# A change to a kernel

A Trainium2 kernel in raw Bass. Each change is traced through the code before it is run; then its result is given, and at the end why.

## The inputs

From the reference program:

~~~python
kernel_name = 'mk_gnn_ffn_d1_gnn_r32_7790d2'
~~~

The reference program's inputs, by name, type and shape:

~~~text
x: float32 [3125, 256]
src: int32 [50000]
dst: int32 [50000]
edge_attr_4: float32 [50000, 4]
edge_attr_8: float32 [50000, 8]
node_vec1: float32 [3125, 1]
L0_gnn_W_sc0: float32 [64, 64]
L0_gnn_W_sc1: float32 [64, 64]
L0_gnn_W_lin1_0: float32 [64, 64]
L0_gnn_W_lin1_1: float32 [64, 64]
L0_gnn_fc_w0: float32 [8, 64]
L0_gnn_fc_w1: float32 [64, 256]
L0_gnn_W_lin2_0: float32 [128, 64]
L0_gnn_W_lin2_1: float32 [128, 64]
L0_ffn_Wr: float32 [256, 8]
L0_ffn_W1s: float32 [256, 1024]
L0_ffn_b1s: float32 [1024]
L0_ffn_W2s: float32 [1024, 256]
L0_ffn_b2s: float32 [256]
L0_ffn_W1p: float32 [8, 256, 1024]
L0_ffn_b1p: float32 [8, 1024]
L0_ffn_W2p: float32 [8, 1024, 256]
L0_ffn_b2p: float32 [8, 256]
~~~

## The kernel

This version passes the check below. Parts that the changes do not touch are left out, as marked.

~~~python
from contextlib import ExitStack
import numpy as np
import concourse.bass as bass
from concourse import mybir
ALU = mybir.AluOpType
ACT = mybir.ActivationFunctionType
F32 = mybir.dt.float32
F32R = mybir.dt.float32r
I32 = mybir.dt.int32
AX_X = mybir.AxisListType.X
P = 128
NODES, FEAT, EDGES = 3125, 256, 50000
MUL, NB, RN, NUM_NEIGH = 64, 8, 64, 16.0
HID, EXPERTS = 1024, 8
EPS = 1e-5
NT = -(-NODES // P)
NPAD = NT * P
# ... lines 18 to 24 left out
TOK = 256
SUB = TOK // P
LEAST = 3
TILES = 2 * NPAD // TOK + 2 + LEAST * (EXPERTS - 2)
PIECES = 8
PLACES = (TILES + 2) * SUB
SLOTS = P * PLACES
KC = FEAT // P
FC = HID // P
SH = GROUP * P
SHH = SH // 2
WW = KC * HID + FC * FEAT
# ... lines 37 to 44 left out
def gnn_moe_kernel(nc, x, src_t, dst_t, dst_w, sh_t, ele_t, z_t, w_sc0, w_sc1, w_l0, w_l1, fc0, fc1, w_20, w_21,
# ... lines 46 to 55 left out
    with ExitStack() as whole:
# ... lines 57 to 62 left out
        counts_i = keep("counts_i", [1, 2 * EXPERTS + 1], I32)
        pos_i = keep("pos_i", [P, NT, 2], I32)
        meta_i = keep("meta_i", [P, NT, 2, 2], I32)
        logits = keep("logits", [P, NT, EXPERTS])
# ... lines 67 to 69 left out
        b1_sb = keep("x_b1", [P, EXPERTS + 1, FC])
# ... lines 71 to 95 left out
def chain_of(eng, sem):
    done = [0]
    def link(ins):
        done[0] += 1
        ins.then_inc(sem, 1)
        eng.wait_ge(sem, done[0])
    return link
def node_block(nc, v):
# ... lines 104 to 113 left out
    with ExitStack() as ctx:
# ... lines 115 to 229 left out
        def _(dve):
# ... lines 231 to 263 left out
            with dve.Fori(0, NG - 1) as h:
# ... lines 265 to 273 left out
            link(nc.vector.scalar_tensor_tensor(out=far[:], in0=first_block[:], scalar=-float(HALF),
                                                in1=span_all[:, :, 1], op0=ALU.mult, op1=ALU.add))
# ... lines 276 to 279 left out
            link(nc.vector.tensor_scalar(rounds[:], rounds[:], 1.0, None, ALU.add))
            link(nc.vector.tensor_copy(rounds_i[:], rounds[0:1, :]))
        @block.scalar
        def _(act):
# ... lines 284 to 310 left out
            def group(h, q, more):
# ... lines 312 to 320 left out
                first = act.snap(g * GROUP) if more else g * GROUP
                act.wait_ge(h_ready, (g + 1) * GROUP)
                act.dma_start(h_tab.rearrange("(t p) f -> p t f", p=P)[:, at(first, GROUP), :],
                              x_sb[:, at(first, GROUP), :]).then_inc(h_out, 16)
# ... lines 325 to 329 left out
            with act.Fori(0, NG // 2) as h:
# ... lines 331 to 335 left out
        def _(pe):
# ... lines 337 to 364 left out
            with pe.Fori(0, NG // 2) as h:
# ... lines 366 to 368 left out
def edge_block(nc, v):
# ... lines 370 to 373 left out
    with ExitStack() as ctx:
# ... lines 375 to 411 left out
        def _(sp):
# ... lines 413 to 417 left out
            with sp.Fori(0, R) as r:
                with sp.Fori(0, T // 2) as k:
# ... lines 420 to 431 left out
        def _(pool):
# ... lines 433 to 438 left out
            with pool.Fori(0, R) as r:
                with pool.Fori(0, T // 2) as k:
# ... lines 441 to 456 left out
        def _(act):
# ... lines 458 to 474 left out
            with act.Fori(0, R) as r:
# ... lines 476 to 478 left out
                with act.Fori(0, T // 2 - 1) as k:
# ... lines 480 to 484 left out
        def _(dve):
# ... lines 486 to 519 left out
            def add_y(r, j, p):
# ... lines 521 to 524 left out
                for lo, tile in ((0, low_tile), (HALF, high_tile)):
                    acc = y_sb[lo:lo + HALF, at(tile), :, :].rearrange("p o a u -> p (o a u)")
                    ins = nc.vector.tensor_tensor(acc, acc, psY[p][lo:lo + HALF, :], ALU.add)
                ins.then_inc(y_done, 1)
            with dve.Fori(0, R) as r:
# ... lines 530 to 536 left out
                step(nc.vector.scalar_tensor_tensor(out=key[:], in0=wb, scalar=-float(HALF), in1=dst_all[:],
                                                    op0=ALU.mult, op1=ALU.add))
                step(nc.vector.tensor_scalar(outside[:], key[:], 0.0, 1000.0, ALU.is_lt, ALU.mult))
                step(nc.vector.tensor_scalar(key[:], key[:], float(P), 1000.0, ALU.is_ge, ALU.mult))
                step(nc.vector.tensor_tensor(key[:], key[:], outside[:], ALU.add))
                step(nc.vector.tensor_tensor(key[:], key[:], residue[:], ALU.add))
                step(nc.vector.tensor_scalar(row_t[:], window[0:1, :], 1.0, 2.0 * NT, ALU.add, ALU.min))
# ... lines 544 to 548 left out
                step(nc.vector.tensor_scalar(window[:], window[:], 2.0, None, ALU.add))
# ... lines 550 to 560 left out
                with dve.Fori(0, T // 2 - 2) as k:
# ... lines 562 to 578 left out
        def _(pe):
# ... lines 580 to 609 left out
            with pe.Fori(0, R) as r:
# ... lines 611 to 613 left out
                with pe.Fori(0, T // 2 - 1) as k:
# ... lines 615 to 622 left out
def update_block(nc, v):
# ... lines 624 to 628 left out
    with ExitStack() as ctx:
# ... lines 630 to 636 left out
        wr = sb("u_wr", [P, KC, EXPERTS])
# ... lines 638 to 649 left out
        scoresT = sb("u_scoresT", [EXPERTS, 2, P])
# ... lines 651 to 670 left out
        def _(sp):
# ... lines 672 to 686 left out
            def store_rows(g, first):
                sp.wait_ge(xn_done, (g + 1) * GROUP)
                for src, dst in ((x_sb[:, at(first, GROUP), :], xnew_d), (xn[:], xn_d)):
                    sp.dma_start(dst[0:NPAD, :].rearrange("(t p) f -> p t f", p=P)[:, at(first, GROUP), :], src
# ... lines 691 to 700 left out
            with sp.Fori(0, NG // 2) as h:
                for q in range(2):
                    first = sp.snap((h * 2 + q + 1) * GROUP)
                    first_col = sp.snap((h * 2 + q) * SH)
                    store_cols(h * 2 + q, q, first_col)
                    store_rows(h * 2 + q + 1, first)
            sp.wait_ge(b1_in, 16)
        @block.gpsimd
        def _(pool):
            with pool.Fori(0, NG) as g:
# ... lines 711 to 715 left out
        def _(dve):
# ... lines 717 to 721 left out
            def graph_result(g, q, j):
                t = g * GROUP + j
                dve.wait_ge(mixed, t + 1 + 2)
                nc.vector.scalar_tensor_tensor(
                    out=gnn[:, j, :], in0=psO[(q + j) % 2][:, 0:FEAT], scalar=zo[:, at(t)],
                    in1=s_sb[:, at(t), :].rearrange("p o f -> p (o f)"), op0=ALU.mult, op1=ALU.add
                ).then_inc(gnn_done, 1)
            def residual(g, j):
# ... lines 730 to 734 left out
                nc.vector.tensor_tensor(row[:, 0:MUL], row[:, 0:MUL], gnn[:, j, 0:MUL], ALU.add)
                cols = row[:, MUL:].rearrange("p (u c) -> p u c", c=3)
                nc.vector.tensor_tensor(cols, cols, gnn[:, j, MUL:].rearrange("p (c u) -> p u c", c=3),
                                        ALU.add).then_inc(x_done, 1)
# ... lines 739 to 780 left out
            with dve.Fori(0, NG // 2) as h:
# ... lines 782 to 788 left out
        def _(act):
# ... lines 790 to 810 left out
            def copy_scores(g, q, j):
# ... lines 812 to 814 left out
                nc.scalar.activation(scoresT[:, i, :], psX[i][0:EXPERTS, FEAT:FEAT + P], ACT.Copy
                                     ).then_inc(scores_ready, 1)
            def copy_logits(g, q):
                act.wait_ge(scores_turned, (g + 1) * GROUP + 2)
                nc.scalar.activation(logits[:, at(g * GROUP, GROUP), :].rearrange("p j e -> p (j e)"),
                                     psL[q][:, 0:GROUP * EXPERTS], ACT.Copy).then_inc(logits_done, 1)
# ... lines 821 to 827 left out
            with act.Fori(0, NG // 2) as h:
# ... lines 829 to 849 left out
        def _(pe):
# ... lines 851 to 877 left out
            def score(g, q, j):
                t, i = g * GROUP + j, (q + j) % 2
                pe.wait_ge(xT_ready, t + 1 + 2)
                for k in range(KC):
                    ins = nc.tensor.matmul(psX[i][0:EXPERTS, FEAT:FEAT + P], wr[:, k, :], xT[:, i, k, :],
                                           start=(k == 0), stop=(k == KC - 1))
                ins.then_inc(scored, 1)
            def turn_scores(g, q, j):
# ... lines 886 to 890 left out
                nc.tensor.transpose(psL[q][:, EXPERTS * j:EXPERTS * (j + 1)], scoresT[:, i, :],
                                    ident[0:EXPERTS, 0:EXPERTS]).then_inc(scores_turned, 1)
# ... lines 893 to 909 left out
            with pe.Fori(0, NG // 2) as h:
# ... lines 911 to 922 left out
def route_steps(nc, v, sb, dve, link, psR, psT):
    logits, pos_i, meta_i, counts_i = v["logits"], v["pos_i"], v["meta_i"], v["counts_i"]
    E = EXPERTS
# ... lines 926 to 958 left out
    def softmax():
        dve.wait_ge(v["exp_done"], 1)
        link(nc.vector.tensor_reduce(total[:], expd[:], AX_X, ALU.add))
# ... lines 962 to 968 left out
    def best_expert(k):
        link(nc.vector.tensor_reduce(pick[:], same[:], AX_X, ALU.max))
        link(nc.vector.tensor_tensor(hot[k][:], falling[:].unsqueeze(1).to_broadcast(TALL), wide(pick[:]), ALU.is_equal))
        if k == 0:
            link(nc.vector.scalar_tensor_tensor(out=rest[:], in0=hot[0][:], scalar=-4.0, in1=gate[:],
                                                op0=ALU.mult, op1=ALU.add))
    def choose():
        link(nc.vector.tensor_tensor(chosen[:], hot[0][:], hot[1][:], ALU.add))
        dve.sem_inc(v["chosen_done"], 1)
        link(nc.vector.tensor_tensor(total[:], best[0][:], best[1][:], ALU.add))
# ... lines 979 to 988 left out
    def doubling(n):
        old, new, d = running[n % 2], running[1 - n % 2], 2 ** n
        nc.vector.tensor_copy(new[:, 0:d, :], old[:, 0:d, :])
        link(nc.vector.tensor_tensor(new[:, d:, :], old[:, d:, :], old[:, 0:NT - d, :], ALU.add))
    def tiles_needed():
        link(nc.vector.tensor_scalar(need[:], run[:, NT - 1, :], float(TOK - 1), None, ALU.add))
# ... lines 995 to 998 left out
    def first_tiles():
        link(nc.vector.tensor_copy(ends[0][:], need[:]))
        at_, d = 0, 1
        while d < E:
            a, b = ends[at_], ends[1 - at_]
            nc.vector.tensor_copy(b[:, 0:d], a[:, 0:d])
            link(nc.vector.tensor_tensor(b[:, d:], a[:, d:], a[:, 0:E - d], ALU.add))
# ... lines 1006 to 1011 left out
    def slots():
        link(nc.vector.tensor_tensor(slot[:], run[:], per_tile[:], ALU.subtract))
        link(nc.vector.tensor_tensor(slot[:], slot[:], rank[:], ALU.add))
        link(nc.vector.scalar_tensor_tensor(out=slot[:], in0=start[:].unsqueeze(1).to_broadcast(TALL),
                                            scalar=float(TOK), in1=slot[:], op0=ALU.mult, op1=ALU.add))
    def place():
        for k in range(2):
            link(nc.vector.tensor_tensor(mine[:], slot[:], hot[k][:], ALU.mult))
            link(nc.vector.tensor_reduce(pos[:, :, k], mine[:], AX_X, ALU.add))
# ... lines 1021 to 1025 left out
        link(nc.vector.scalar_tensor_tensor(out=pos[:], in0=row[:], scalar=float(PLACES), in1=pos[:],
                                            op0=ALU.mult, op1=ALU.add))
# ... lines 1028 to 1034 left out
def load_w2(eng, raw, w2, e, sem):
    eng.dma_start(raw[:, KC * HID:].rearrange("p (k f) -> p k f", k=FC),
                  w2[at(e)].rearrange("o (k p) f -> p (o k) f", p=P)).then_inc(sem, 16)
def expert_blocks(nc, v):
    with ExitStack() as ctx:
# ... lines 1040 to 1043 left out
        b2_sb = sb("x_b2", [P, EXPERTS + 1, FEAT])
        slot_rows = sb("x_slot_rows", [P, SUB, FEAT])
        slot_index = sb("x_slot_index", [P, SUB], I32)
        meta_all = sb("x_meta_all", [P, TILES + 2, SUB, 2], I32)
# ... lines 1048 to 1062 left out
def down_product(nc, ps, hhi, hlo, whi, wlo, f):
    for n, (h, w) in enumerate(((hhi, whi), (hhi, wlo), (hlo, whi))):
        ins = nc.tensor.matmul(ps, h, w2_part(w, f), start=(f == 0 and n == 0), stop=(f == FC - 1 and n == 2))
    return ins
def shared_block(nc, v):
# ... lines 1068 to 1070 left out
    with ExitStack() as ctx:
# ... lines 1072 to 1080 left out
        hhi = sb("s_hhi", [P, FC, SH], F32R)
        hlo = sb("s_hlo", [P, FC, SH], F32R)
        biased = sb("s_biased", [P, 2, FEAT])
        ob = sb("s_ob", [P, GROUP, FEAT])
        TALL = [P, NT, EXPERTS]
        falling = sb("r_falling", [P, EXPERTS])
# ... lines 1087 to 1108 left out
        UP = 2 * FC
        @block.sync
        def _(sp):
# ... lines 1112 to 1121 left out
            sp.dma_start(b2_sb[:], v["b2"].rearrange("(o e) f -> o e f", o=1).to_broadcast([P, EXPERTS + 1, FEAT])
# ... lines 1123 to 1133 left out
            with sp.Fori(1, NG - 1) as h:
# ... lines 1135 to 1149 left out
        def _(pool):
            pool.iota(falling[:], [[-1, EXPERTS]], base=EXPERTS, channel_multiplier=0,
# ... lines 1152 to 1176 left out
        def _(act):
# ... lines 1178 to 1198 left out
            with act.Fori(0, NG - 1) as h:
# ... lines 1200 to 1207 left out
        def _(dve):
# ... lines 1209 to 1222 left out
            def output(g, j):
                t = g * GROUP + j
                dve.wait_ge(down_done, t + 1 + GROUP)
                nc.vector.tensor_tensor(biased[:, j % 2, :], psB[j % 2][:, 0:FEAT], b2_sb[:, 0, :], ALU.add
                                        ).then_inc(biased_done, 1)
                dve.wait_ge(biased_done, t + 1)
                nc.vector.tensor_tensor(ob[:, j, :], biased[:, j % 2, :], xnew[:, j, :], ALU.add
                                        ).then_inc(ob_done, 1)
# ... lines 1231 to 1250 left out
            for j in range(GROUP):
# ... lines 1252 to 1264 left out
                output(0, j)
            place()
            with dve.Fori(0, NG - 1) as h:
# ... lines 1268 to 1271 left out
                output(g, 0)
# ... lines 1273 to 1276 left out
                for j in range(1, GROUP):
                    output(g, j)
# ... lines 1279 to 1281 left out
        def _(pe):
# ... lines 1283 to 1289 left out
            def down(g, j):
                t = g * GROUP + j
                pe.wait_ge(ob_done, t + 1 if j == 0 else t)
                for f in range(FC):
# ... lines 1294 to 1298 left out
            def count():
                pe.wait_ge(chosen_done, 1)
                flat = chosen[:].rearrange("p t e -> p (t e)")
                nc.tensor.matmul(psR[:, 0:NT * EXPERTS], v["earlier"][:], flat, start=True, stop=True)
                nc.tensor.matmul(psT[:, 0:NT * EXPERTS], v["ones"][:], flat, start=True, stop=True).then_inc(counted, 1)
# ... lines 1304 to 1308 left out
            with pe.Fori(0, NG - 1) as h:
# ... lines 1310 to 1315 left out
def gather_rows(nc, pool, v, s):
    index, rows, meta_all = v["slot_index"], v["slot_rows"], v["meta_all"]
    for m in range(SUB):
        ins = pool.tensor_copy(index[:, m:m + 1], meta_all[:, at(s), m, 0:1].rearrange("p o c -> p (o c)"))
    ins.then_inc(v["index_set"], 1)
    pool.wait_ge(v["index_set"], s + 1)
    pool.sem_inc(v["gather_go"], 1)
    for m in range(SUB):
        pool.indirect_dma_start(
            out=rows[:, m, :], out_offset=None, in_=v["xn_d"],
            in_offset=bass.IndirectOffsetOnAxis(ap=index[:, m:m + 1], axis=0)).then_inc(v["rows_in"], 16)
def routed_block(nc, v):
    raw, whi, wlo, b1_sb, b2_sb = v["raw"], v["whi"], v["wlo"], v["b1_sb"], v["b2_sb"]
    w1, w2, out, ident, counts_i = (v[k] for k in ("w1", "w2", "out", "ident", "counts_i"))
    rows, meta_all = v["slot_rows"], v["meta_all"]
    with ExitStack() as ctx:
        def sb(name, shape, dt=F32):
            return ctx.enter_context(nc.sbuf_tensor(name, shape, dt))
        def pb(name):
            return ctx.enter_context(nc.psum_tensor(name, [P, 512], F32))
        def sem(name):
            return ctx.enter_context(nc.semaphore(name))
        index = [sb(f"q_index{m}", [P, 1], I32) for m in range(SUB)]
        xhi = sb("q_xhi", [P, 2, KC, TOK], F32R)
        xlo = sb("q_xlo", [P, 2, KC, TOK], F32R)
        hf = [sb(f"q_hf{i}", [P, TOK]) for i in range(FC)]
        hhi = sb("q_hhi", [P, FC, TOK], F32R)
        hlo = sb("q_hlo", [P, FC, TOK], F32R)
        biased = sb("q_biased", [P, SUB, FEAT])
        ob = [sb(f"q_ob{m}", [P, FEAT]) for m in range(SUB)]
        psA = [pb(f"q_psA{i}") for i in range(4)]
        psB = ctx.enter_context(nc.psum_tensor("q_psB", [P, 2, 512 // FEAT, FEAT], F32))
        psX = pb("q_psX")
        rows_in, w1_in, w2_in = v["rows_in"], v["w1_in"], v["w2_in"]
        added, add_go, ob_free = sem("q_added"), sem("q_add_go"), sem("q_ob_free")
        begun, turned, split_go = sem("q_begun"), sem("q_turned"), sem("q_split_go")
        xhi_done, xlo_done = sem("q_xhi_done"), sem("q_xlo_done")
        w1_hi, w1_lo, w2_hi, w2_lo = sem("q_w1_hi"), sem("q_w1_lo"), sem("q_w2_hi"), sem("q_w2_lo")
        up_done, gelu_done, hhi_done, hlo_done = sem("q_up_done"), sem("q_gelu_done"), sem("q_hhi_done"), sem("q_hlo_done")
        down_done, biased_done, ob_done = sem("q_down_done"), sem("q_biased_done"), sem("q_ob_done")
        block = ctx.enter_context(nc.Block())
        HALF_W = PIECES // 2
        def within(value, most=TILES - 1):
            return nc.s_assert_within(value, 0, most, skip_runtime_bounds_check_because=
                                      "the experts' tiles add up to TILES at most")
        def extent(eng, e):
            n = eng.value_load(counts_i[0:1, e:e + 1], min_val=LEAST, max_val=TILES)
            first = eng.value_load(counts_i[0:1, EXPERTS + e:EXPERTS + e + 1], min_val=LEAST * e, max_val=TILES - LEAST)
            return n, first
        def further(eng, n, first, tile):
            with eng.Fori(2, n) as i:
                tile(within(first + i))
        def piece(w, part, n):
            width = WW // PIECES
            return w[:, (part * HALF_W + n) * width:(part * HALF_W + n + 1) * width]
        @block.sync
        def _(sp):
            for e in range(3, EXPERTS + 1):
                sp.wait_ge(w1_lo, (e - 2) * HALF_W)
                load_w1(sp, raw, w1, e, w1_in)
                sp.wait_ge(w2_lo, (e - 2) * HALF_W)
                load_w2(sp, raw, w2, e, w2_in)
        @block.gpsimd
        def _(pool):
            pool.sem_inc(ob_free, 3 * SUB)
            def add(d, m):
                pool.wait_ge(ob_done, d * SUB + m + 1 + 2 * SUB)
                pool.sem_inc(add_go, 1)
                pool.indirect_dma_start(
                    out=out, out_offset=bass.IndirectOffsetOnAxis(ap=index[m][:], axis=0),
                    in_=ob[m][:], in_offset=None, compute_op=ALU.add).then_inc(added, 16)
            def landed(d, m):
                pool.wait_ge(added, (d * SUB + m + 1) * 16)
                pool.sem_inc(ob_free, 1)
            def rows_of(s):
                pool.wait_ge(turned, s)
                gather_rows(nc, pool, v, s)
            all_but_two = pool.value_load(counts_i[0:1, 2 * EXPERTS:2 * EXPERTS + 1], min_val=LEAST * EXPERTS - 2,
                                          max_val=TILES - 2)
            for s in range(1, 4):
                rows_of(s)
            rows_of(4)
            pool.wait_ge(v["o_out"], 16 * NG)
            add(0, 0)
            landed(0, 0)
            add(0, 1)
            with pool.Fori(1, all_but_two) as d:
                rows_of(within(d + 4, TILES + 1))
                landed(d - 1, 1)
                add(d, 0)
                landed(d, 0)
                add(d, 1)
            for d in range(2):
                landed(all_but_two + (d - 1), 1)
                add(all_but_two + d, 0)
                landed(all_but_two + d, 0)
                add(all_but_two + d, 1)
            landed(all_but_two + 1, 1)
            pool.wait_ge(rows_in, (all_but_two + 4) * SUB * 16)
        @block.scalar
        def _(act):
            act.sem_inc(gelu_done, 4)
            def columns(s):
                side = act.snap(s % 2)
                act.wait_ge(turned, s + 1)
                act.wait_ge(xlo_done, s + 1)
                nc.scalar.activation(xhi[:, at(side), :, :].rearrange("p o k n -> p (o k n)"), psX[:, 0:KC * TOK], ACT.Copy
                                     ).then_inc(xhi_done, 1)
            def tile(s, e, after=None):
                for f in range(FC):
                    act.wait_ge(up_done, s * FC + f + 1)
                    act.wait_ge(hlo_done, s * FC + f + 1)
                    nc.scalar.activation(hf[f][:], psA[f % 4][:, 0:TOK], ACT.Gelu, bias=b1_sb[:, e + 1, f:f + 1]
                                         ).then_inc(gelu_done, 1)
                    if f == 1:
                        columns(s + 1)
                    if after is not None and f < HALF_W:
                        after(f)
            columns(0)
            for e in range(EXPERTS):
                n, first = extent(act, e)
                def split_w2(i, e=e, first=first):
                    if i == 0:
                        act.wait_ge(down_done, first + 1)
                        act.wait_ge(w2_in, 16 * e)
                    nc.scalar.activation(piece(whi[(e + 1) % 2], 1, i), piece(raw, 1, i), ACT.Copy).then_inc(w2_hi, 1)
                def split_w1(i, e=e):
                    if i == 0:
                        act.wait_ge(w1_in, 16 * (e + 1))
                    nc.scalar.activation(piece(whi[e % 2], 0, i), piece(raw, 0, i), ACT.Copy).then_inc(w1_hi, 1)
                tile(first, e, split_w2 if e > 0 else None)
                tile(within(first + 1), e, split_w1 if e + 1 < EXPERTS else None)
                act.sem_inc(begun, 1)
                further(act, n, first, lambda s, e=e: tile(s, e))
        @block.vector
        def _(dve):
            dve.sem_inc(hlo_done, FC)
            dve.sem_inc(ob_done, 2 * SUB)
            dve.sem_inc(biased_done, 2 * SUB)
            dve.sem_inc(xlo_done, 1)
            def split_x(s):
                side = dve.snap(s % 2)
                dve.wait_ge(xhi_done, s + 1)
                nc.vector.tensor_tensor(xlo[:, at(side), :, :].rearrange("p o k n -> p (o k n)"), psX[:, 0:KC * TOK],
                                        xhi[:, at(side), :, :].rearrange("p o k n -> p (o k n)").bitcast(F32),
                                        ALU.subtract).then_inc(xlo_done, 1)
            def high(s, f):
                dve.wait_ge(gelu_done, s * FC + f + 1 + 4)
                nc.vector.tensor_copy(hhi[:, f, :], hf[f][:]).then_inc(hhi_done, 1)
            def low(s, f):
                dve.wait_ge(hhi_done, s * FC + f + 1)
                nc.vector.tensor_tensor(hlo[:, f, :], hf[f][:], hhi[:, f, :].bitcast(F32), ALU.subtract
                                        ).then_inc(hlo_done, 1)
            def output(s, e):
                side = dve.snap(s % 2)
                done = within(s - 2)
                dve.wait_ge(ob_free, s * SUB + SUB)
                dve.wait_ge(down_done, s + 1)
                for m in range(SUB):
                    nc.vector.tensor_copy(index[m][:], meta_all[:, at(done), m, 0:1].rearrange("p o c -> p (o c)"))
                    nc.vector.tensor_tensor(biased[:, m, :], psB[:, at(side), m, :].rearrange("p o f -> p (o f)"),
                                            b2_sb[:, e + 1, :], ALU.add).then_inc(biased_done, 1)
                for m in range(SUB):
                    dve.wait_ge(biased_done, s * SUB + m + 1)
# ... lines 1480 to 1486 stand in the diff
                        high(s, f + 1)
# ... lines 1488 to 1493 stand in the diff
                        after(f)
            split_x(0)
            for e in range(EXPERTS):
                n, first = extent(dve, e)
                def split_w2(i, e=e):
                    dve.wait_ge(w2_hi, (e - 1) * HALF_W + i + 1)
                    w = (e + 1) % 2
                    nc.vector.tensor_tensor(piece(wlo[w], 1, i), piece(raw, 1, i), piece(whi[w], 1, i).bitcast(F32),
                                            ALU.subtract).then_inc(w2_lo, 1)
                def split_w1(i, e=e):
                    dve.wait_ge(w1_hi, e * HALF_W + i + 1)
                    w = e % 2
# ... lines 1506 to 1516 stand in the diff
            def turn(s):
                pe.wait_ge(rows_in, (s + 1) * SUB * 16)
                pe.wait_ge(xlo_done, s + 1)
                for k in range(KC):
                    for m in range(SUB):
                        ins = nc.tensor.transpose(psX[:, TOK * k + P * m:TOK * k + P * m + P],
                                                  rows[:, m, P * k:P * k + P],
                                                  ident[:])
                ins.then_inc(turned, 1)
            def down(s, e, f, side, fresh=False):
                h = e % 2
                if fresh and f % 2 == 0:
                    pe.wait_ge(w2_lo, (e - 1) * HALF_W + f // 2 + 1)
                    pe.sem_inc(begun, 1)
                pe.wait_ge(hlo_done, s * FC + f + 1 + FC)
                if f == 0:
                    pe.wait_ge(ob_done, s * SUB + SUB)
                for m in range(SUB):
                    for k, (a, w) in enumerate(((hhi, whi[1 - h]), (hhi, wlo[1 - h]), (hlo, whi[1 - h]))):
                        ins = nc.tensor.matmul(psB[:, at(side), m, :].rearrange("p o f -> p (o f)"),
                                               a[:, f, P * m:P * m + P], w2_part(w, f),
                                               start=(f == 0 and m == 0 and k == 0), stop=(f == FC - 1 and k == 2),
                                               skip_group_check=True)
                if f == FC - 1:
                    ins.then_inc(down_done, 1)
            def tile(s, e, done=None, fresh=False, apart=False):
                h = e % 2
                side = pe.snap(s % 2)
                if done is not None:
                    done_side = pe.snap(done[0] % 2)
                if apart:
                    for f in range(FC):
                        down(*done, f, done_side)
                for f in range(FC):
                    if done is not None and not apart:
                        down(*done, f, done_side, fresh)
                    if f == 0:
                        pe.wait_ge(xlo_done, s + 2)
                    pe.wait_ge(gelu_done, s * FC + f + 1)
                    up_product(nc, psA[f % 4][:, 0:TOK], whi[1 - h], wlo[1 - h],
                               lambda k: xhi[:, at(side), k, :].rearrange("p o n -> p (o n)"),
                               lambda k: xlo[:, at(side), k, :].rearrange("p o n -> p (o n)"), f).then_inc(up_done, 1)
                    if f == 1:
                        turn(s + 1)
            pe.sem_inc(down_done, 2)
            turn(0)
            for e in range(EXPERTS):
                n, first = extent(pe, e)
                if e > 0:
                    pe.wait_ge(w1_lo, e * HALF_W)
                    pe.sem_inc(begun, 1)
                tile(first, e, (within(first - 1), e - 1) if e > 0 else None)
                tile(within(first + 1), e, (first, e), e > 0)
                further(pe, n, first, lambda s, e=e: tile(s, e, (within(s - 1), e), apart=e == EXPERTS - 1))
            last = within(first + n - 1)
            side = pe.snap(last % 2)
            for f in range(FC):
                down(last, EXPERTS - 1, f, side)
def kernel(**inputs):
    import concourse.bacc as bacc
    from concourse.bass_utils import run_bass_kernel_spmd
    a = {k: np.asarray(v) for k, v in inputs.items()}
    def rows(m, n, mode="constant"):
        return np.pad(m, [(0, n - m.shape[0])] + [(0, 0)] * (m.ndim - 1), mode=mode)
    src = rows(a["src"], EPAD, "edge").reshape(T * C, P).T
    dst = rows(a["dst"], EPAD, "edge")
    sh = rows(a["edge_attr_4"], EPAD).reshape(T, C, P, 4).transpose(2, 0, 1, 3).reshape(P, T * C * 4)
    fc1 = a["L0_gnn_fc_w1"]
    columns = [fc1[:, MUL * k:MUL * (k + 1)] for k in (1, 0, 3, 2)]
    b1 = np.concatenate([a["L0_ffn_b1s"][None], a["L0_ffn_b1p"]]).reshape(EXPERTS + 1, FC, P).transpose(2, 0, 1)
    arrays = {
        "x": rows(a["x"], NPAD),
        "src_t": src,
        "dst_t": dst.reshape(T * C, P).T,
        "dst_w": dst.reshape(T, STEP),
        "sh_t": sh,
        "ele_t": rows(a["edge_attr_8"], EPAD).T,
        "z_t": rows(a["node_vec1"], NPAD).reshape(NT, P).T,
        "w_sc0": a["L0_gnn_W_sc0"],
        "w_sc1": a["L0_gnn_W_sc1"],
# ... lines 1597 to 1604 left out
        "b1": b1.reshape(P, (EXPERTS + 1) * FC),
# ... lines 1606 to 1618 left out
~~~

## The check

Each version is built for the chip and then run in the instruction-level simulator with its race detector on. The run must end, and the outputs must be finite and agree with the reference within bounds. A version can fail by a data race, a semaphore race, a deadlock, NaN or inf, wrong values, a read of memory that it has not written, or a refusal by the build. The simulator fills memory that was never written with NaN and refuses most reads of bytes that still belong to an earlier tile.

## Change 1, to the kernel above

~~~diff
--- before.py
+++ after.py
@@ -1480,7 +1480,7 @@
                     nc.vector.tensor_scalar(ob[m][:], biased[:, m, :],
                                             meta_all[:, at(done), m, 1:2].rearrange("p o c -> p (o c)").bitcast(F32),
                                             None, ALU.mult).then_inc(ob_done, 1)
-            def tile(s, e, done=None, after=None):
+            def tile(s, e, done=None, after=None, early=None, late=None):
                 high(s, 0)
                 for f in range(FC):
                     if f + 1 < FC:
@@ -1488,6 +1488,10 @@
                     low(s, f)
                     if f == 0 and done is not None:
                         output(*done)
+                    if f == 1 and early is not None:
+                        output(*early)
+                    if f == FC - 1 and late is not None:
+                        output(*late)
                     if f == 2:
                         split_x(s + 1)
                     if after is not None and f < HALF_W:
@@ -1506,11 +1510,12 @@
                     nc.vector.tensor_tensor(piece(wlo[w], 0, i), piece(raw, 0, i), piece(whi[w], 0, i).bitcast(F32),
                                             ALU.subtract).then_inc(w1_lo, 1)
                 tile(first, e, (first, e - 1) if e > 0 else None, split_w2 if e > 0 else None)
+                last = e == EXPERTS - 1
                 tile(within(first + 1), e, (within(first + 1), e - 1) if e > 0 else None,
-                     split_w1 if e + 1 < EXPERTS else None)
+                     None if last else split_w1, late=(within(first + 2), e) if last else None)
                 dve.sem_inc(begun, 1)
-                further(dve, n, first, lambda s, e=e: tile(s, e, (s, e)))
-            output(first + n, EXPERTS - 1)
+                further(dve, n, first, lambda s, e=e, last=last:
+                        tile(s, e, None if last else (s, e), early=(within(s + 1, TILES), e) if last else None))
             output(first + n + 1, EXPERTS - 1)
         @block.tensor
         def _(pe):
~~~

### Trace

1. The hunks, in order.
 - DVE `tile` gains `early` and `late`.
 - `output(*early)` runs at f==1 and `output(*late)` at f==FC-1. `output` touches `ob_free`, `down_done`, `biased_done`, `ob_done`, `index`, `biased`, `ob` and `psB`.
 - The last expert's second tile gets `late=(first+2, e)`.
 - The last expert's further tiles drop `done=(s,e)` and take `early=(s+1, e)`.
 - The tail `output(first + n, ...)` is removed and `output(first + n + 1, ...)` stays.
 - PE, ACT and Pool are unchanged.

2. Is every tile output exactly once? `output(s)` handles tile s-2. Let F be the last expert's `first`, and N = F+n the total.
 - Tile F: `done=(F, e-1)` gives tile F-2.
 - Tile F+1: `done` gives F-1, and `late` gives F.
 - Further tiles s=F+2..N-1: `early` gives tile s-1, so F+1..N-2.
 - The tail gives N-1.
 Nothing is missed or repeated. The expert for F is e itself, so the bias row `e+1` is right.

3. Bounds: `within(s + 1, TILES)` has s+1 ≤ N ≤ TILES, and inside `output` the value s-2 is a tile number. The closure `lambda s, e=e, last=last` binds both. No new memory is named, so space is unchanged.

4. Does `late` wait for something PE cannot give? It waits `down_done >= F+3`. Primed with 2, that means the downs of tiles 0..F. PE `tile(F+1, e, (F,e), True)` is interleaved: down(F,7) precedes up(F+1,7). The DVE call comes after `low(F+1,7)`, which already needed gelu 7 and so up(F+1,7). Satisfied.

5. Does `early` meet `down_done`? At DVE tile s it waits `down_done >= s+2`, meaning tile s-1's down. PE `apart` runs all eight down(s-1,f) before up(s,0). Those need hlo of tile s-1, which is complete. Satisfied as well.

6. PSUM: `psB` is [P,2,2,256] F32, 4 KiB, so one 2 KiB bank per side. While `output` reads side (s-1)%2, PE's next down is tile s on the other side. The reuse by tile s+1 waits `ob_done >= (s+1)*2+2`. With 4 primed, that is tiles 0..s-1 output. No collision follows.

7. Now `ob_free`. For tile d, `output(d+2)` waits `ob_free >= 2(d+2)+2 = 2d+6`. Pool primes it with `3 * SUB` = 6, so 2d landings are needed, the last being `landed(d-1, 1)`. In the Pool loop that call stands in iteration d after `rows_of(within(d + 4, TILES + 1))`, which begins with `pool.wait_ge(turned, s)`, so turned ≥ d+4. PE's `turn(x)` brings turned to x+1, so turn(d+3) is required, and PE issues it in tile d+2 at f==1.

8. The old placement: tile d was output in DVE tile d+2 at f==0, after low(d+2,0) and high(d+2,1). PE tile d+2 reaches f==1 without that output: its down(d+1,0) waits `ob_done` ≥ 2d+4, which is satisfied by outputs 0..d-1. up(.,1) needs only the gelus of the previous tile. The chain is open there.

9. `late`, with d=F in DVE tile F+1: it needs turn(F+3), in PE tile F+2.
 - That tile is `apart` and first runs down(F+1,0..7), needing hlo of F+1. low(F+1,7) precedes the late call, so this is met.
 - down f==0 waits ob_done ≥ 2(F+1)+2, i.e. outputs 0..F-1. F-1 was output at f==0.
 - up(F+2,0) needs `xlo_done` ≥ F+4, i.e. split_x(F+2), done at f==2 of tile F+1.
 - turn(F+3) needs rows F+3, from Pool iteration F-1, before its landings.
 No cycle at this call.

10. `early`, with d=s-1 in DVE tile s at f==1. If d lies in the Pool loop (d ≤ N-3), it needs turned ≥ s+3, i.e. turn(s+2), issued in PE tile s+1 at f==1. Being `apart`, PE tile s+1 first runs down(s,f), whose `pe.wait_ge(hlo_done, s * FC + f + 1 + FC)` for f=2 needs low(s,2). DVE stands inside `output` after low(s,1), so low(s,2) is never issued. turn(s+2) would also need split_x(s+1), at f==2. Cycle: DVE `ob_free` → Pool `turned` → PE `hlo_done` → DVE.

11. Concrete numbers, F=30, n=4, N=34, FC=8. At s=32, d=31, DVE waits ob_free ≥ 68, i.e. 62 landings. Pool has at most landed(30,0), 61 landings, value 67. It sits in rows_of(35) with turned ≥ 35. PE has completed turn(33) in tile 32, value 34. PE tile 33 starts down(32,·) and stops at f=2 for low(32,2). Everything stands still, on every schedule.

12. Does the case n=3 escape? Only s=N-1 runs, d=N-2. Its landed(N-3,1) is after the loop. The loop's last iteration, d=N-3, needs rows_of(N+1), turned ≥ N+1, which is turn(N) in PE tile N-1=s at f==1. DVE has already done split_x(s), and PE needs nothing later. So n=3 runs clean, and the fault depends on the last expert's count.

13. How large is n? Two choices per node over 8 experts give 3125*2/8 ≈ 781 rows, and 768 is the most that three tiles of 256 hold. An average expert thus needs four tiles; a slightly light expert needs three. The real counts depend on the data and on the routing lines left out.

14. Forecast: memory order, PSUM and counts hold. The fault is a certain hang when the last expert has four or more tiles, which is somewhat more likely than three. With three tiles the riskiest access is the early `psB` read, closed by `dve.wait_ge(down_done, s + 1)`.

Verdict before the run: it deadlocks (chance of passing: 35 in 100).

### Result

The version deadlocked.

~~~text
DeadlockException: Deadlock detected!
simulate(): machine quiescent with 17 timeline(s) still parked — deadlock:
  Core 0: PL waits for PE, PE waits for DVE, DVE waits for PL.
  The program has branches, so an instruction said to be still to come may never run.
  Core 0: PL is stuck at I-15329 (FusedRegOps, just before kernel.py:1319): q_turned (Sem236) is 29 and must be >= 30. PE I-14983 (Matmult, kernel.py:1527) adds 1 on each pass of its loop, and PE is stuck in that loop at I-14882.
  Core 0: PE is stuck at I-14882 (Matmult, kernel.py:1541): q_hlo_done (Sem247) is 226 and must be >= 227. DVE I-9961 (TensorTensor, kernel.py:1467) adds 1 on each pass of its loop, and DVE is stuck in that loop at I-9978; 7 more instructions would add to it.
  Core 0: DVE is stuck at I-9978 (RegisterAlu, j
~~~

## Trying a fix

Step 10's cycle, with tile 26: Pool's `q_turned` 29 of 30 is `rows_of(30)`, PE's `q_hlo_done` 226 of 227 is down(27, 2), and DVE, whose line is cut, fits `output(28)` wanting `landed(25, 1)`. Pool must publish that landing before `rows_of`; a later DVE call cannot help.

~~~diff
--- before.py
+++ after.py
@@ -1401,6 +1401,6 @@
             add(0, 1)
             with pool.Fori(1, all_but_two) as d:
+                landed(d - 1, 1)
                 rows_of(within(d + 4, TILES + 1))
-                landed(d - 1, 1)
                 add(d, 0)
                 landed(d, 0)
~~~

`output` of tile d now needs only `rows_of(d + 3)`, hence turn(d+2), which PE issues in tile d+1 before up(d+1,2). DVE has already waited for that gelu in high(d+1,2), so the cycle is open. `landed(d - 1, 1)` waits only for an add already issued, and all counts and memory stay unchanged. The remaining risk is a race in the earlier `psB`, `index` or `ob` uses, guarded by `down_done` and `ob_free`; passing is likely. Chance of passing: 91 in 100.

The patched version passed the check.

The pass confirms that putting `landed(d - 1, 1)` first opens the cycle under this check's data; the patched version was not run on a chip. The patch cures the fault and keeps the change, but gives up the overlap of the gather with the earlier add. "a later DVE call cannot help" is false: `early` at `f == FC - 1`, after `low(s, 7)` and `split_x(s + 1)`, would let PE reach turn(s+2). So Pool's order was one place to open the cycle, not the only one.

## Why change 1 failed

The deciding rule comes from the code: each engine stops at its wait, so a wait can be met only by increments that do not stand behind it. Before the change, the output held back nothing that PE needed on its way to the required turn. By the code's waits a chip would hang too (not run); the Trainium skill's page on debugging hangs names unsatisfiable semaphore waits as a usual cause.

The trace in hindsight. The forecast was right. Steps 7 and 10 decided it and hold. Step 11 used assumed values; the message shows the same cycle at an earlier tile. Step 13 rested on an average and on routing lines left out. The result settles its doubt: the first stalling tile is F+2, so likely F=25, and d=26 inside the Pool loop requires N of at least 29, hence four or more tiles for the last expert. The n=3 branch of step 12 is not run. The patched version moves the landing ahead of the gather, so the wait of step 7 no longer reaches turn(d+3).

To carry over. When a consumer is moved earlier, recount each wait in it through the other engines' program order, including unrelated waits that stand before the awaited increment, such as a gather ahead of a landing.
